# A change to a kernel

A Trainium2 kernel in raw Bass. Each change is traced through the code before it is run; then its result is given, and at the end why.

## The inputs

The reference program's inputs, by name, type and shape:

~~~text
x: float32 [16, 256, 128]
ctx_1024: float32 [16, 64, 128]
L0_xattn_Wq: float32 [128, 128]
L0_xattn_bq: float32 [128]
L0_xattn_Wk: float32 [128, 128]
L0_xattn_bk: float32 [128]
L0_xattn_Wv: float32 [128, 128]
L0_xattn_bv: float32 [128]
L0_xattn_Wo: float32 [128, 128]
L0_xattn_bo: float32 [128]
L0_ffn_Wr: float32 [128, 8]
L0_ffn_br: float32 [8]
L0_ffn_W1: float32 [8, 128, 512]
L0_ffn_b1: float32 [8, 512]
L0_ffn_W2: float32 [8, 512, 128]
L0_ffn_b2: float32 [8, 128]
~~~

## The kernel

This version passes the check below. Parts that the changes do not touch are left out, as marked.

~~~python
import numpy as np
import concourse.bass as bass
from concourse import mybir
from contextlib import ExitStack
F32 = mybir.dt.float32
F32R = mybir.dt.float32r
U32 = mybir.dt.uint32
ALU = mybir.AluOpType
ACT = mybir.ActivationFunctionType
AX_X = mybir.AxisListType.X
P = 128
HEADS = 16
SLOTS = 4
EPS = 1e-5
_WIDTHS = [("ident", P), ("wq_t", P), ("wk_t", P), ("wr", 8), ("bq_col", 1), ("bk_col", 1), ("head_mask", SLOTS),
           ("half_mask", 2), ("max_rows", 2), ("v_fill", 32), ("wv_t", P), ("wo_t", P),
           ("bv_rep", P), ("bo_row", P), ("br_row", 8)]
COL = {}
_at = 0
for _name, _w in _WIDTHS:
    COL[_name] = (_at, _at + _w)
    _at += _w
CONST_W = _at
FIRST_W = COL["wv_t"][0]
def xattn_moe_kernel(nc, x, ctx_t, consts, experts, out):
    B, TOK, D = x.shape
    KEYS = ctx_t.shape[2]
    QT = TOK // P
    HD = D // HEADS
    FC = 4
    F = FC * P
    NE = experts.shape[0]
    HALF = P // 2
    GROUPS = 4
    PAIRS = HEADS // 2
    SCALE = 1.0 / float(np.sqrt(np.float32(HD)))
    assert D == P and QT == 2 and 2 * KEYS == P and HD == 8 and SLOTS == 4 and B == 16
    with ExitStack() as ctx:
        def sb(name, shape, dt=F32):
            return ctx.enter_context(nc.sbuf_tensor(name, shape, dt))
        def psum(name):
            return ctx.enter_context(nc.psum_tensor(name, [P, 2, TOK], F32))
        def sem(name):
            return ctx.enter_context(nc.semaphore(name))
        QB = 3
# ... lines 46 to 50 left out
        eps_sb = sb("eps_sb", [P, QT])
        zeros = sb("zeros", [P, TOK])
        table_in = sb("table_in", [P, QT])
        stats1 = sb("stats1", [P, 2, QT, 6])
# ... lines 55 to 60 left out
        mv2 = sb("mv2", [P, 2, QT, 2])
        rstd2 = sb("rstd2", [P, 2, QT, 1])
        ve2 = sb("ve2", [P, 2, QT, 1])
        xn1 = sb("xn1", [P, B, QT, D])
        xn1_t = sb("xn1_t", [P, TOK])
        q_parts = sb("q_parts", [P, 2, 2, TOK], F32R)
        q_stack = sb("q_stack", [P, QB, SLOTS, TOK], F32R)
        k_parts = sb("k_parts", [P, 2, B * KEYS], F32R)
        k_stack = sb("k_stack", [P, SLOTS, B * KEYS])
        k_all = sb("k_all", [P, SLOTS, B * KEYS], F32R)
        k_diag = sb("k_diag", [P, SLOTS, B, 2, KEYS], F32R)
        v_all = sb("v_all", [P, B, PAIRS, 2 * HD, 2])
        negmax = sb("negmax", [P, 2, QT, HEADS])
        negmax_t = sb("negmax_t", [HEADS, 2, TOK], F32R)
        probs_t = sb("probs_t", [P, PAIRS, TOK])
        heads_sb = sb("heads_sb", [P, 2, TOK])
        numer = sb("numer", [P, 2, TOK])
        denom = sb("denom", [P, 2, TOK])
        inv_sum = sb("inv_sum", [P, TOK])
        attn_t = sb("attn_t", [P, TOK])
        bo_all = sb("bo_all", [P, D])
        x_bo = sb("x_bo", [P, 2, QT, D])
        x1 = sb("x1", [P, 3, QT, D])
        x1_b2 = sb("x1_b2", [P, QT, D])
        xn2 = sb("xn2", [P, 2, QT, D])
        xn2_t = sb("xn2_t", [P, 2, TOK])
        tok_sum = sb("tok_sum", [P, 2])
        route = sb("route", [1, NE])
        route_top = sb("route_top", [1, 8])
        expert_id = sb("expert_id", [1, 2, 8], U32)
        EW = F + FC + F + D
        ew = sb("ew", [P, 2, EW])
        hid_t = sb("hid_t", [P, FC, TOK])
        y_sb = sb("y_sb", [P, 2, QT, D])
        bank_a, bank_b, bank_c, bank_d, bank_e, bank_f, bank_g, bank_q = [psum(f"bank_{k}") for k in "abcdefgq"]
        MAX_BANK = [bank_a, bank_b, bank_c, bank_d]
        SCORE_BANK = [bank_e, bank_f, bank_a, bank_b]
        UP_BANK = [bank_c, bank_d]
        def const(name):
            a, b = COL[name]
            return cst[:, a:b]
        def const_col(name, k):
            a = COL[name][0] + k
            return cst[:, a:a + 1]
        def b1_of(par, c):
            return ew[:, par, F + c:F + c + 1]
        def w2_of(par, c):
            return ew[:, par, F + FC + c * D:F + FC + (c + 1) * D]
        def b2_of(par):
            return ew[:, par, F + FC + F:EW]
        def flat(bank):
            return bank.rearrange("p a t -> p (a t)")
        XLOADS = [0, 1, 2, 4, 10, B]
        PIECE = 4
        CLOADS = [0, 4, 8, B]
        STATS_AT = {-3: (0,), -2: (1,), 0: (2, 3), 1: (4, 5), 2: (6, 7), **{t: (t + 5,) for t in range(3, B - 5)}}
        SCALE_AT = {-3: ((0, 1),), -2: ((1, 2),), 0: ((2, 3),), 1: ((3, 4),), 2: ((4, 6),), 3: ((6, 8),),
                    **{t: ((t + 4, t + 5),) for t in range(4, B - 4)}}
        XN_AT = {1: (3,), 2: (4,), 3: (5,), 4: (6, 7), **{t: (t + 3,) for t in range(5, B - 3)}}
        LATE = 1
        ENDING = 2
        V_AT = {1: 1, 2: 2, 3: 3}
        FILLERS = {1: 2, 2: 1, 3: 1, 4: 2}
        RAMP = 5
        def late(n):
            return n < LATE
        def ending(n):
            return n >= ENDING
        ON_DVE = 2
# ... lines 130 to 134 left out
        max_in = [sem(f"max_in{k}") for k in range(QB)]
# ... lines 136 to 148 left out
        st1_done = sem("st1_done")
        max_done = sem("max_done")
        qlo_done = sem("qlo_done")
        inv_done = sem("inv_done")
# ... lines 153 to 164 left out
        qhi_done = sem("qhi_done")
        maxt_done = sem("maxt_done")
        hid_done = sem("hid_done")
        exp_done = sem("exp_done")
        heads_out = sem("heads_out")
        xn2t_done = sem("xn2t_done")
        k_proj = sem("k_proj")
        v_proj = sem("v_proj")
        bv_proj = sem("bv_proj")
        tr1_done = sem("tr1_done")
        q_proj = sem("q_proj")
        smax_done = sem("smax_done")
        tmax_done = sem("tmax_done")
        s_done = sem("s_done")
        pv_done = sem("pv_done")
        o_proj = sem("o_proj")
        tr2_done = sem("tr2_done")
        logit_done = sem("logit_done")
        up_done = sem("up_done")
        down_done = sem("down_done")
        zeros_set = sem("zeros_set")
        half_set = sem("half_set")
        kzero_pool = sem("kzero_pool")
        nm1_done = sem("nm1_done")
        shift1_done = sem("shift1_done")
        kdiag_done = sem("kdiag_done")
        vfill_done = sem("vfill_done")
        ve1_done = sem("ve1_done")
        rstd1_done = sem("rstd1_done")
        ve2_done = sem("ve2_done")
        rstd2_done = sem("rstd2_done")
        xn2_done = sem("xn2_done")
        attn_done = sem("attn_done")
        xbo_done = sem("xbo_done")
        x1b2_done = sem("x1b2_done")
        STEPS = range(-3, B + 6)
        def maxt_bank(n):
            return bank_d if n < RAMP else bank_f
        def live(n):
            return 0 <= n < B
        KGROUPS = [(0, PIECE), (PIECE, 2 * PIECE), (2 * PIECE, B)]
        def k_bank(g):
            return flat(bank_f) if g == 2 else bank_g[:, 1, :]
        def k_cols(g):
            return slice(KGROUPS[g][0] * KEYS, KGROUPS[g][1] * KEYS)
        def v_bank(c):
            return bank_g[:, c // 3, :]
        def cols_of(c):
            return slice(c * PIECE * KEYS, (c + 1) * PIECE * KEYS)
        block = ctx.enter_context(nc.Block())
        @block.sync
        def _(sp):
            def load_x(k):
                a, b = XLOADS[k], XLOADS[k + 1]
                sp.dma_start(x_sb[:, a:b], x[a:b].rearrange("b (p q) d -> p b q d", q=QT)).then_inc(x_in[k], 16)
# ... lines 220 to 223 left out
            def stack_k(g):
                cols = k_cols(g)
                if g == 0:
                    sp.wait_ge(kzero_dve, 1)
                else:
                    sp.wait_ge(kzero_pool, 1)
                sp.wait_ge(khi_done, g + 1)
                for row in range(2):
                    sp.dma_start(k_stack[row::4, :, cols], k_parts[:, 0, cols].bitcast(F32)
                                 ).then_inc(kstack_in[g], 16)
                sp.wait_ge(klo_done, g + 1)
                sp.dma_start(k_stack[2::4, :, cols], k_parts[:, 1, cols].bitcast(F32)).then_inc(kstack_in[g], 16)
            def stack_q_high(n):
                buf = n % QB
                sp.wait_ge(qhi_done, n + 1)
                if n <= 1:
                    sp.wait_ge(qzero_done, n + 1)
                if n == 2:
                    sp.wait_ge(qzero_pool, 1)
                if n >= QB:
                    sp.wait_ge(s_done, GROUPS * (n - QB + 1))
                for row in (0, 2):
                    sp.dma_start(q_stack[row::4, buf].bitcast(F32), q_parts[:, n % 2, 0, :].bitcast(F32)
                                 ).then_inc(qstack_in[buf], 16)
            def stack_q_low(n):
                buf = n % QB
                sp.wait_ge(qlo_done, n + 1)
                sp.dma_start(q_stack[1::4, buf].bitcast(F32), q_parts[:, n % 2, 1, :].bitcast(F32)
                             ).then_inc(qstack_in[buf], 16)
            def stack_max(n):
                buf = n % QB
                sp.wait_ge(maxt_done, n + 1)
                if n >= QB:
                    sp.wait_ge(s_done, GROUPS * (n - QB + 1))
                sp.dma_start(q_stack[3::32, buf].bitcast(F32), negmax_t[:, n % 2, :].bitcast(F32)
                             ).then_inc(max_in[buf], 16)
            def split_heads(n):
                sp.wait_ge(heads_out, n + 1)
                if n >= 2:
                    sp.wait_ge(inv_done, n - 1)
                sp.dma_start(denom[:, n % 2], heads_sb[1::2]).then_inc(denom_in, 16)
                if n >= 2:
                    sp.wait_ge(attn_done, n - 1)
                sp.dma_start(numer[:, n % 2], heads_sb[0::2]).then_inc(numer_in, 16)
            def load_expert(n):
                par = n % 2
                sp.wait_ge(id_done, n + 1)
                if n >= 2:
                    sp.wait_ge(down_done, n - 1)
                    sp.wait_ge(x1b2_done, n - 1)
                e = sp.value_load(expert_id[0:1, par, 0:1], min_val=0, max_val=NE - 1)
                for a, b, landed in ((0, F + FC, up_in), (F + FC, EW, down_in)):
                    sp.dma_start(ew[:, par, a:b], experts[bass.ds(e, 1), :, a:b].rearrange("o p c -> p (o c)")
                                 ).then_inc(landed[par], 16)
            def store_y(n):
                par = n % 2
                sp.wait_ge(y_done, n + 1)
                sp.dma_start(out[n:n + 1].rearrange("b (p q) d -> p (b q d)", q=QT),
                             y_sb[:, par].rearrange("p q d -> p (q d)")).then_inc(y_out[par], 16)
            for t in STEPS:
                if live(t - 6):
                    store_y(t - 6)
                if live(t - 2):
                    split_heads(t - 2)
                if live(t + 1) and t < RAMP:
                    stack_q_high(t + 1)
                if live(t - 4) and not late(t - 4):
                    load_expert(t - 4)
                if live(t):
                    stack_max(t)
                if live(t + 1) and t >= RAMP:
                    stack_q_high(t + 1)
                if live(t + 1):
# ... lines 297 to 312 left out
        def _(pool):
# ... lines 314 to 318 left out
            def zero_q():
                nc.gpsimd.memset(q_stack[:, 2].bitcast(F32), 0.0).then_inc(qzero_pool, 1)
            def scale1(a, b):
                group = slice(a, b)
                def like(c):
                    return c[:].unsqueeze(1).unsqueeze(3).to_broadcast([P, b - a, QT, 1])
# ... lines 325 to 351 left out
            def diag_k(c, h):
                some = slice(PIECE * c, PIECE * (c + 1))
                pool.wait_ge(kstack_in[min(c, 2)], 16 * 3)
                nc.gpsimd.tensor_scalar(k_diag[:, :, some, h, :],
                                        k_stack[:, :, cols_of(c)].rearrange("p s (b k) -> p s b k", k=KEYS),
                                        const_col("half_mask", h), const_col("max_rows", h), ALU.mult, ALU.add
                                        ).then_inc(kdiag_done, 1)
            def fill_v(c):
                mine = v_all[:, PIECE * c:PIECE * (c + 1)].rearrange("p b c r k -> p (b c) (r k)")
                nc.gpsimd.tensor_copy(mine, const("v_fill").unsqueeze(1).to_broadcast([P, PIECE * PAIRS, 32])
                                      ).then_inc(vfill_done, 1)
            def add_bo(n):
                if n == 0:
                    pool.wait_ge(bo_done, 1)
                if n >= 2:
                    pool.wait_ge(x1_done, n - 1)
                nc.gpsimd.tensor_tensor(x_bo[:, n % 2], x_sb[:, n],
                                        bo_all[:].unsqueeze(1).to_broadcast([P, QT, D]), ALU.add
                                        ).then_inc(xbo_done, 1)
            def normalise_heads(n):
                pool.wait_ge(inv_done, n + 1)
                pool.wait_ge(numer_in, 16 * (n + 1))
                if n >= 1:
                    pool.wait_ge(o_proj, n)
                nc.gpsimd.tensor_tensor(attn_t[:], numer[:, n % 2], inv_sum[:], ALU.mult).then_inc(attn_done, 1)
            def add_b2(n):
                par = n % 2
                pool.wait_ge(down_in[par], 16 * (n // 2 + 1))
                if n >= 1:
                    pool.wait_ge(y_done, n)
                nc.gpsimd.tensor_tensor(x1_b2[:], x1[:, n % 3], b2_of(par).unsqueeze(1).to_broadcast([P, QT, D]),
                                        ALU.add).then_inc(x1b2_done, 1)
# ... lines 384 to 414 left out
        def _(act):
            act.dma_start(cst[:, 0:FIRST_W], consts[:, 0:FIRST_W]).then_inc(cst_in[0], 16)
            act.dma_start(cst[:, FIRST_W:], consts[:, FIRST_W:]).then_inc(cst_in[1], 16)
            for k in (1, 2):
                some = slice(CLOADS[k], CLOADS[k + 1])
                act.dma_start(ctx_sb[:, some], ctx_t[some].rearrange("b p k -> p b k")).then_inc(ctx_in[k], 16)
            act.wait_ge(half_set, 1)
            nc.scalar.activation(table_in[:], minus_half[:], ACT.Exp)
            def high_k(g):
                act.wait_ge(k_proj, g + 1)
                nc.scalar.activation(k_parts[:, 0, k_cols(g)], k_bank(g), ACT.Identity, bias=const("bk_col")
                                     ).then_inc(khi_done, 1)
            def place_k(c, slots):
                act.wait_ge(khi_done, min(c, 2) + 1)
                for m in slots:
                    nc.scalar.activation(k_all[:, m, cols_of(c)], k_parts[:, 0, cols_of(c)].bitcast(F32), ACT.Copy,
                                         scale=const_col("head_mask", m)).then_inc(kall_act, 1)
            def v_of(c):
                act.wait_ge(v_proj, c + 1)
                act.wait_ge(vfill_done, c + 1)
                for h in range(2):
                    rows = slice(HALF * h, HALF * (h + 1))
                    mine = v_all[rows, PIECE * c:PIECE * (c + 1)].rearrange("p b c r k -> p (b c) r k")
                    nc.scalar.copy(mine[:, :, HD * h:HD * (h + 1), 0],
                                   v_bank(c)[rows].rearrange("p (c d) -> p c d", d=HD)).then_inc(v_act, 1)
            def normalise_x(n):
                act.wait_ge(shift1_done, n + 1 - ON_DVE)
                for q in range(QT):
                    nc.scalar.activation(xn1[:, n, q, :], x_sb[:, n, q, :], ACT.Identity, bias=shift1[:, n, q, :],
                                         scale=rstd1[:, n, q, :]).then_inc(xn1_act, 1)
            def high_q(n):
                par = n % 2
                act.wait_ge(q_proj, n + 1)
                if n >= 2:
                    act.wait_ge(qstack_in[(n - 2) % QB], 48 * ((n - 2) // QB + 1))
                    act.wait_ge(smax_done, n - 1)
                nc.scalar.activation(q_parts[:, par, 0, :], bank_q[:, 1, :], ACT.Identity,
                                     bias=const("bq_col")).then_inc(qhi_done, 1)
            def exp_group(n, g):
                act.wait_ge(s_done, GROUPS * n + g + 1)
                if g == 0 and n >= 1:
                    act.wait_ge(pv_done, n)
                nc.scalar.activation(probs_t[:, 2 * g:2 * g + 2, :], SCORE_BANK[g][:], ACT.Exp,
                                     scale=SCALE).then_inc(exp_done, 1)
            def copy_heads(n):
                act.wait_ge(pv_done, n + 1)
                if n >= 1:
                    act.wait_ge(numer_in, 16 * n)
                    act.wait_ge(denom_in, 16 * n)
                nc.scalar.copy(heads_sb[:], bank_g[:]).then_inc(heads_out, 1)
            def xn2_transposed(n):
                par = n % 2
                act.wait_ge(tr2_done, n + 1)
                if n >= 2:
                    act.wait_ge(up_done, 2 * (n - 1))
                    act.wait_ge(logit_done, n - 1)
                nc.scalar.activation(xn2_t[:, par, :], bank_f[:, 0, :], ACT.Identity,
                                     accum_out=tok_sum[:, par:par + 1]).then_inc(xn2t_done, 1)
            def max_transposed(n):
                par = n % 2
                act.wait_ge(tmax_done, n + 1)
                if n >= 2:
                    act.wait_ge(max_in[(n - 2) % QB], 16 * ((n - 2) // QB + 1))
                nc.scalar.copy(negmax_t[:, par, :], maxt_bank(n)[0:HEADS, 0, :]).then_inc(maxt_done, 1)
            def xn1_transposed(n):
                act.wait_ge(tr1_done, n + 1)
                if n >= 1:
                    act.wait_ge(q_proj, n)
                nc.scalar.copy(xn1_t[:], bank_e[:, 0, :]).then_inc(xn1t_done, 1)
            def relu(n, half):
                par = n % 2
                if half == 0:
                    act.wait_ge(up_in[par], 16 * (n // 2 + 1))
                    if n >= 1:
                        act.wait_ge(down_done, n)
                for c in (2 * half, 2 * half + 1):
                    act.wait_ge(up_done, 2 * n + half + 1)
                    nc.scalar.activation(hid_t[:, c, :], UP_BANK[half][:, c % 2, :], ACT.Relu,
                                         bias=b1_of(par, c)).then_inc(hid_done, 1)
            for t in STEPS:
# ... lines 495 to 499 left out
                if live(t - 2):
                    copy_heads(t - 2)
                if live(t + 1) and t < RAMP:
                    xn1_transposed(t + 1)
                    high_q(t + 1)
                if t == 0:
                    high_k(1)
                if live(t - 4) and late(t - 4):
                    xn2_transposed(t - 4)
                if live(t - 1):
                    exp_group(t - 1, 0)
                    exp_group(t - 1, 1)
                if live(t) and t < RAMP:
                    max_transposed(t)
                if live(t - 1):
                    exp_group(t - 1, 2)
                    exp_group(t - 1, 3)
                if t == 0:
                    v_of(0)
                    normalise_x(2)
                    high_k(2)
                    place_k(1, range(SLOTS))
                if t in V_AT:
                    v_of(V_AT[t])
                if live(t + 1) and t >= RAMP:
                    high_q(t + 1)
                if live(t - 5):
                    relu(t - 5, 0)
                    if live(t):
                        max_transposed(t)
                    relu(t - 5, 1)
                for n in XN_AT.get(t, ()):
                    normalise_x(n)
                if live(t + 2) and t >= RAMP - 1:
                    xn1_transposed(t + 2)
                if t in (5, 6):
                    place_k(2, (2 * t - 10, 2 * t - 9))
                if t in (7, 8):
                    place_k(3, (2 * t - 14, 2 * t - 13))
                if live(t - 3) and ending(t - 3):
                    xn2_transposed(t - 3)
        @block.tensor
        def _(pe):
            ident = const("ident")
            def keep_busy(bank, times):
                for _ in range(times):
                    nc.tensor.matmul(bank[:, 1, :], zeros[:, 0:P], zeros[:], start=True, stop=True)
            pe.wait_ge(zeros_set, 1)
            keep_busy(bank_f, 4)
            pe.wait_ge(cst_in[0], 16)
            def project_k(g):
                pe.wait_ge(ctx_in[g], 16)
                if g == 1:
                    pe.wait_ge(klo_done, 1)
                if g == 2:
                    pe.wait_ge(bo_done, 1)
                nc.tensor.matmul(k_bank(g), const("wk_t"), ctx_sb[:, KGROUPS[g][0]:KGROUPS[g][1]],
                                 start=True, stop=True).then_inc(k_proj, 1)
            def project_v(c):
                if c == 0:
                    pe.wait_ge(cst_in[1], 16)
                    pe.wait_ge(klo_done, 2)
                if c == 1:
                    pe.wait_ge(klo_done, 2)
                    pe.wait_ge(v_act, 2)
                if c >= 2:
                    pe.wait_ge(heads_out, c - 1)
                if c == 3:
                    pe.wait_ge(x1_done, 1)
                for k in range(PIECE):
                    for h in range(2):
                        mm = nc.tensor.matmul(v_bank(c)[HALF * h:HALF * (h + 1), k * HALF:(k + 1) * HALF],
                                              ctx_sb[:, PIECE * c + k, :], const("wv_t")[:, HALF * h:HALF * (h + 1)],
                                              start=True, stop=True, tile_position=(0, HALF * h))
                mm.then_inc(v_proj, 1)
            def project_bv():
                pe.wait_ge(cst_in[1], 16)
                nc.tensor.matmul(bank_f[:, 0, 0:P], const("bv_rep"), const("wo_t"), start=True, stop=True
                                 ).then_inc(bv_proj, 1)
            def scores_for_max(n):
                par = n % 2
                pe.wait_ge(qhi_done, n + 1)
                pe.wait_ge(kall_dve, 1)
                pe.wait_ge(kall_act, 4 * (n // PIECE) + 1)
                if n >= 1:
                    pe.wait_ge(max_done, 4 * n)
                if 1 <= n <= RAMP:
                    pe.wait_ge(maxt_done, n)
                if n >= 2:
                    pe.wait_ge(exp_done, GROUPS * (n - 1))
                if n >= 6:
                    pe.wait_ge(hid_done, 4 * (n - 5))
                for q in range(QT):
                    for tile in range(4):
                        rows = slice(32 * tile, 32 * (tile + 1))
                        mm = nc.tensor.matmul(MAX_BANK[tile][:, q, :], q_parts[rows, par, 0, q * P:(q + 1) * P],
                                              k_all[rows, :, n * KEYS:(n + 1) * KEYS], start=True, stop=True,
                                              tile_position=(32 * tile, 0))
                mm.then_inc(smax_done, 1)
            def heads_product(n):
                if live(n - 4):
                    pe.wait_ge(y_done, n - 3)
                elif live(n - 2):
                    pe.wait_ge(x1_done, n - 1)
                if n >= 1:
# ... lines 605 to 607 left out
                if n in (1, 2):
                    pe.wait_ge(v_act, 4 + 2 * n)
                pe.wait_ge(exp_done, GROUPS * (n + 1))
                for c in range(PAIRS):
                    tile, a = c % 4, c // 4
                    mm = nc.tensor.matmul(bank_g[32 * tile:32 * (tile + 1), a, :],
                                          v_all[:, n, c].rearrange("p r k -> p (r k)"), probs_t[:, c, :],
                                          start=True, stop=True, tile_position=(0, 32 * tile))
                mm.then_inc(pv_done, 1)
            def logits(n):
                par = n % 2
                pe.wait_ge(xn2t_done, n + 1)
                if late(n) and n + 4 < RAMP:
                    pe.wait_ge(qlo_done, n + 6)
                elif live(n + 4):
                    pe.wait_ge(qlo_done, n + 5)
                if n >= 1:
                    pe.wait_ge(route_done, n)
                nc.tensor.matmul(bank_q[0:1, 0, 0:NE], tok_sum[:, par:par + 1], const("wr"),
                                 start=True, stop=True).then_inc(logit_done, 1)
            def scores_t(n):
                buf = n % QB
                pe.wait_ge(qstack_in[buf], 48 * (n // QB + 1))
                pe.wait_ge(max_in[buf], 16 * (n // QB + 1))
                if n < 3 * PIECE:
                    pe.wait_ge(kdiag_done, 2 * (n // PIECE + 1))
                else:
                    pe.wait_ge(kdiag_done, 8)
                if n == 0:
                    pe.wait_ge(klo_done, 3)
                pe.wait_ge(xn1t_done, min(n + 3, B))
                for shalf in range(2):
                    if shalf == 0 and n >= 3:
                        pe.wait_ge(xn2t_done, n - 2)
                    if shalf == 1 and live(n + 1):
                        pe.wait_ge(max_done, 4 * (n + 1) + 2)
                    for low in range(2):
                        for i in range(2):
                            rows = slice(HALF * i, HALF * (i + 1))
                            slot = 2 * shalf + low
                            mm = nc.tensor.matmul(SCORE_BANK[2 * shalf + i][:, low, :],
                                                  k_diag[rows, slot, n].rearrange("p h k -> p (h k)"),
                                                  q_stack[rows, buf, slot, :], start=True, stop=True)
                            if low == 1:
                                mm.then_inc(s_done, 1)
            def project_o(n):
                pe.wait_ge(attn_done, n + 1)
                if live(n + 1):
                    pe.wait_ge(heads_out, n + 2)
                elif live(n - 3):
                    pe.wait_ge(y_done, n - 2)
                for q in range(QT):
                    mm = nc.tensor.matmul(bank_g[:, 0, q * P:(q + 1) * P], attn_t[:, q * P:(q + 1) * P],
                                          const("wo_t"), start=True, stop=True)
                mm.then_inc(o_proj, 1)
            def project_q(n):
                pe.wait_ge(xn1t_done, n + 1)
                if n >= 1:
                    pe.wait_ge(qlo_done, n)
                if n <= RAMP:
                    if live(n - 6):
                        pe.wait_ge(route_done, n - 5)
                elif live(n - 5):
                    pe.wait_ge(route_done, n - 4)
                nc.tensor.matmul(bank_q[:, 1, :], const("wq_t"), xn1_t[:], start=True, stop=True
                                 ).then_inc(q_proj, 1)
            def transpose_max(n):
                par = n % 2
                pe.wait_ge(max_done, 4 * (n + 1))
                if n >= RAMP:
                    pe.wait_ge(exp_done, GROUPS * (n - 1) + 2)
                for q in range(QT):
                    mm = nc.tensor.transpose(maxt_bank(n)[0:HEADS, 0, q * P:(q + 1) * P], negmax[:, par, q, :], ident)
                mm.then_inc(tmax_done, 1)
            def up(n, half):
                par = n % 2
                if half == 0:
                    pe.wait_ge(up_in[par], 16 * (n // 2 + 1))
                if live(n + 5):
                    pe.wait_ge(max_done, 4 * (n + 5) + 3 + half)
                elif n >= 1:
                    pe.wait_ge(hid_done, 4 * (n - 1) + 2 * half + 2)
                for c in (2 * half, 2 * half + 1):
                    mm = nc.tensor.matmul(UP_BANK[half][:, c % 2, :], ew[:, par, c * P:(c + 1) * P],
                                          xn2_t[:, par, :], start=True, stop=True)
                mm.then_inc(up_done, 1)
            def transpose1(n):
                if n < ON_DVE:
                    pe.wait_ge(xn1_dve, QT * (n + 1))
                else:
                    pe.wait_ge(xn1_act, QT * (n + 1 - ON_DVE))
                if live(n - 3):
                    pe.wait_ge(exp_done, GROUPS * (n - 3) + 1)
                if n >= 1:
                    pe.wait_ge(xn1t_done, n)
                for q in range(QT):
                    mm = nc.tensor.transpose(bank_e[:, 0, q * P:(q + 1) * P], xn1[:, n, q, :], ident)
                mm.then_inc(tr1_done, 1)
            def down(n, half):
                par = n % 2
                if half == 0:
                    pe.wait_ge(down_in[par], 16 * (n // 2 + 1))
                    if live(n + 2):
                        pe.wait_ge(x1_done, n + 3)
                    elif n >= 1:
                        pe.wait_ge(y_done, n)
                pe.wait_ge(hid_done, 4 * n + 2 * half + 2)
                for c in (2 * half, 2 * half + 1):
                    for q in range(QT):
                        mm = nc.tensor.matmul(bank_g[:, 0, q * P:(q + 1) * P], hid_t[:, c, q * P:(q + 1) * P],
                                              w2_of(par, c), start=(c == 0 and q == 0), stop=(c == FC - 1),
                                              skip_group_check=True)
                if half == 1:
                    mm.then_inc(down_done, 1)
            def transpose2(n):
                par = n % 2
                pe.wait_ge(xn2_done, QT * (n + 1))
                if live(n + 3) and n + 3 >= RAMP:
                    pe.wait_ge(maxt_done, n + 4)
                elif live(n + 2):
                    pe.wait_ge(exp_done, GROUPS * (n + 2) + 2)
                else:
                    pe.wait_ge(xn2t_done, n)
                for q in range(QT):
                    mm = nc.tensor.transpose(bank_f[:, 0, q * P:(q + 1) * P], xn2[:, par, q, :], ident)
                mm.then_inc(tr2_done, 1)
            for t in STEPS:
                if t == -2:
                    project_k(0)
                    keep_busy(bank_f, 2)
                if live(t):
                    scores_for_max(t)
# ... lines 740 to 743 left out
                if t == 0:
                    keep_busy(bank_e, 1)
                if live(t + 1) and t < RAMP:
                    transpose1(t + 1)
                    if 2 <= t < RAMP - 1:
                        keep_busy(bank_f, 1)
                    project_q(t + 1)
                if t == -1:
                    project_bv()
                if t == 0:
                    project_k(1)
                if t == 3:
                    project_o(0)
                if live(t - 4) and late(t - 4):
                    transpose2(t - 4)
                if live(t - 4) and not late(t - 4):
                    logits(t - 4)
                if live(t - 1):
                    scores_t(t - 1)
                if t == 0:
                    keep_busy(bank_e, 2)
                if live(t) and t < RAMP:
                    transpose_max(t)
                if t == 0:
                    project_v(0)
                    project_k(2)
                if t in V_AT:
                    project_v(V_AT[t])
                if live(t - 3) and t > 3:
                    project_o(t - 3)
                if t in FILLERS:
                    keep_busy(bank_c, FILLERS[t])
                if live(t - 4) and late(t - 4):
                    logits(t - 4)
                if live(t + 1) and t >= RAMP:
                    project_q(t + 1)
                if live(t - 5):
                    up(t - 5, 0)
                    if live(t):
                        transpose_max(t)
                    up(t - 5, 1)
                if live(t + 2) and t >= RAMP - 1:
                    transpose1(t + 2)
                if live(t - 5):
                    down(t - 5, 0)
                    down(t - 5, 1)
                if live(t - 3) and ending(t - 3):
                    transpose2(t - 3)
        @block.vector
        def _(dve):
            nc.vector.memset(k_stack[:, :, 0:4 * KEYS], 0.0).then_inc(kzero_dve, 1)
            nc.vector.memset(q_stack[:, 0].bitcast(F32), 0.0).then_inc(qzero_done, 1)
            def low_k(g):
                dve.wait_ge(khi_done, g + 1)
                nc.vector.scalar_tensor_tensor(
                    out=k_parts[:, 1, k_cols(g)], in0=k_bank(g), scalar=const("bk_col"),
                    in1=k_parts[:, 0, k_cols(g)].bitcast(F32), op0=ALU.add, op1=ALU.subtract).then_inc(klo_done, 1)
            def place_k():
                dve.wait_ge(khi_done, 1)
                for m in range(3):
                    st = nc.vector.tensor_scalar(k_all[:, m, cols_of(0)], k_parts[:, 0, cols_of(0)].bitcast(F32),
                                                 const_col("head_mask", m), None, ALU.mult)
                st.then_inc(kall_dve, 1)
            def add_bias_rows():
                dve.wait_ge(bv_proj, 1)
                nc.vector.tensor_tensor(bo_all[:], bank_f[:, 0, 0:P], const("bo_row"), ALU.add).then_inc(bo_done, 1)
            def normalise_x(n):
                dve.wait_ge(rstd1_done, n + 1)
                for q in range(QT):
                    nc.vector.tensor_scalar(xn1[:, n, q, :], x_sb[:, n, q, :], mv1[:, n, q, 0:1],
                                            rstd1[:, n, q, :], ALU.subtract, ALU.mult).then_inc(xn1_dve, 1)
            def add_y(n):
                par = n % 2
                dve.wait_ge(down_done, n + 1)
                dve.wait_ge(x1b2_done, n + 1)
                if n >= 2:
                    dve.wait_ge(y_out[par], 16 * (n // 2))
                nc.vector.tensor_tensor(y_sb[:, par], bank_g[:, 0, :].rearrange("p (q d) -> p q d", q=QT),
                                        x1_b2[:], ALU.add).then_inc(y_done, 1)
            def reduce_max(n, tiles):
                par = n % 2
                if tiles[0] == 0:
                    dve.wait_ge(smax_done, n + 1)
                    if n >= 2:
                        dve.wait_ge(tmax_done, n - 1)
                for tile in tiles:
                    nc.vector.tensor_reduce(negmax[:, par, :, SLOTS * tile:SLOTS * (tile + 1)],
                                            MAX_BANK[tile][:].rearrange("p q (s k) -> p q s k", k=KEYS),
                                            AX_X, ALU.max, negate=True).then_inc(max_done, 1)
            def route_logits(n):
                dve.wait_ge(logit_done, n + 1)
                if n >= 1:
                    dve.wait_ge(id_done, n)
                nc.vector.scalar_tensor_tensor(out=route[:], in0=bank_q[0:1, 0, 0:NE], scalar=1.0 / TOK,
                                               in1=const("br_row")[0:1], op0=ALU.mult, op1=ALU.add
                                               ).then_inc(route_done, 1)
            def route_best(n):
                dve.wait_ge(route_done, n + 1)
                nc.vector.max(route_top[:], route[:]).then_inc(top_done, 1)
                dve.wait_ge(top_done, n + 1)
                if n >= 2:
                    dve.wait_ge(up_in[n % 2], 16 * (n // 2))
                nc.vector.max_index(expert_id[:, n % 2, :], route_top[:], route[:]).then_inc(id_done, 1)
            def add_x1(n):
                par = n % 2
                dve.wait_ge(o_proj, n + 1)
                dve.wait_ge(xbo_done, n + 1)
                if n >= 3:
                    dve.wait_ge(x1b2_done, n - 2)
                nc.vector.tensor_tensor(x1[:, n % 3], bank_g[:, 0, :].rearrange("p (q d) -> p q d", q=QT),
                                        x_bo[:, par], ALU.add).then_inc(x1_done, 1)
            def stats2_of(n):
                par = n % 2
                dve.wait_ge(x1_done, n + 1)
                for q in range(QT):
                    st = nc.vector.bn_stats(stats2[:, par, q, :], x1[:, n % 3, q, :])
                st.then_inc(st2_raw, 1)
                dve.wait_ge(st2_raw, n + 1)
                if n >= 2:
                    dve.wait_ge(xn2_done, QT * (n - 1))
                for q in range(QT):
                    st = nc.vector.bn_aggr(mv2[:, par, q, :], stats2[:, par, q, :])
                st.then_inc(st2_done, 1)
            def stats1_of(n):
                par = n % 2
                for k, first in enumerate(XLOADS[:-1]):
                    if n == first:
                        dve.wait_ge(x_in[k], 16)
                for q in range(QT):
                    st = nc.vector.bn_stats(stats1[:, par, q, :], x_sb[:, n, q, :])
                st.then_inc(st1_raw, 1)
                dve.wait_ge(st1_raw, n + 1)
                for q in range(QT):
                    st = nc.vector.bn_aggr(mv1[:, n, q, :], stats1[:, par, q, :])
                st.then_inc(st1_done, 1)
            def low_q(n):
                par = n % 2
                dve.wait_ge(qhi_done, n + 1)
                if n >= 2:
                    dve.wait_ge(qstack_in[(n - 2) % QB], 48 * ((n - 2) // QB + 1))
                nc.vector.scalar_tensor_tensor(
                    out=q_parts[:, par, 1, :], in0=bank_q[:, 1, :], scalar=const("bq_col"),
                    in1=q_parts[:, par, 0, :].bitcast(F32), op0=ALU.add, op1=ALU.subtract
                ).then_inc(qlo_done, 1)
            def invert_sums(n):
                dve.wait_ge(denom_in, 16 * (n + 1))
                if n >= 1:
                    dve.wait_ge(attn_done, n)
                nc.vector.reciprocal(inv_sum[:], denom[:, n % 2]).then_inc(inv_done, 1)
            for t in STEPS:
                if t == -2:
                    normalise_x(0)
                    dve.wait_ge(cst_in[0], 16)
                    place_k()
                if t == -1:
                    low_k(0)
                    normalise_x(1)
                if live(t - 6):
                    add_y(t - 6)
                if live(t):
                    reduce_max(t, (0, 1))
                if live(t - 4) and not late(t - 4):
                    route_logits(t - 4)
                if t == 1:
                    low_k(2)
                if live(t):
                    reduce_max(t, (2, 3))
                if live(t - 4) and not late(t - 4):
                    route_best(t - 4)
                if live(t + 1) and 0 <= t < RAMP:
                    low_q(t + 1)
                if t == 0:
                    low_k(1)
                    nc.vector.memset(q_stack[:, 1].bitcast(F32), 0.0).then_inc(qzero_done, 1)
                if live(t - 3):
                    add_x1(t - 3)
                    stats2_of(t - 3)
                if live(t - 4) and late(t - 4):
                    route_logits(t - 4)
                    route_best(t - 4)
                if live(t + 1) and t >= RAMP:
                    low_q(t + 1)
                for n in STATS_AT.get(t, ()):
                    stats1_of(n)
                if t == -1:
                    low_q(0)
                    dve.wait_ge(cst_in[1], 16)
                    add_bias_rows()
                if live(t - 2):
                    invert_sums(t - 2)
_ARGS = ["x", "ctx_t", "consts", "experts"]
def kernel(**inputs):
# ... lines 936 to 939 left out
    B, TOK, D = x.shape
    KEYS = ctx.shape[1]
    W1, W2 = a["L0_ffn_W1"], a["L0_ffn_W2"]
    NE, _, F = W1.shape
    HD = D // HEADS
    f32 = np.float32
    feature = np.arange(D).reshape(2, 2, SLOTS, HD)
    rows_of = feature.transpose(0, 1, 3, 2).reshape(D)
    by_slot = feature.reshape(2, 2, 2, 2, HD)
# ... lines 949 to 975 left out
    ], axis=2)
# ... lines 977 to 979 left out
    for name in _ARGS:
        v = np.ascontiguousarray(arrays[name])
        in_map[f"in_{name}"] = v
        args.append(nc.dram_tensor(f"in_{name}", v.shape, mybir.dt.from_np(v.dtype), kind="ExternalInput").ap())
    args.append(nc.dram_tensor("out_y", x.shape, F32, kind="ExternalOutput").ap())
# ... lines 985 to 988 left out
~~~

## The check

Each version is built for the chip and then run in the instruction-level simulator with its race detector on. The run must end, and the outputs must be finite and agree with the reference within bounds. A version can fail by a data race, a semaphore race, a deadlock, NaN or inf, wrong values, a read of memory that it has not written, or a refusal by the build. The simulator fills memory that was never written with NaN and refuses most reads of bytes that still belong to an earlier tile.

## Change 1, to the kernel above

~~~diff
--- before.py
+++ after.py
@@ -70,8 +70,8 @@
         k_all = sb("k_all", [P, SLOTS, B * KEYS], F32R)
         k_diag = sb("k_diag", [P, SLOTS, B, 2, KEYS], F32R)
         v_all = sb("v_all", [P, B, PAIRS, 2 * HD, 2])
-        negmax = sb("negmax", [P, 2, QT, HEADS])
-        negmax_t = sb("negmax_t", [HEADS, 2, TOK], F32R)
+        negmax = sb("negmax", [P, 2, HEADS, QT])
+        negmax_t = sb("negmax_t", [2 * HEADS, 2, P])
         probs_t = sb("probs_t", [P, PAIRS, TOK])
         heads_sb = sb("heads_sb", [P, 2, TOK])
         numer = sb("numer", [P, 2, TOK])
@@ -174,7 +174,6 @@
         tr1_done = sem("tr1_done")
         q_proj = sem("q_proj")
         smax_done = sem("smax_done")
-        tmax_done = sem("tmax_done")
         s_done = sem("s_done")
         pv_done = sem("pv_done")
         o_proj = sem("o_proj")
@@ -198,8 +197,6 @@
         xbo_done = sem("xbo_done")
         x1b2_done = sem("x1b2_done")
         STEPS = range(-3, B + 6)
-        def maxt_bank(n):
-            return bank_d if n < RAMP else bank_f
         def live(n):
             return 0 <= n < B
         KGROUPS = [(0, PIECE), (PIECE, 2 * PIECE), (2 * PIECE, B)]
@@ -255,8 +252,8 @@
                 sp.wait_ge(maxt_done, n + 1)
                 if n >= QB:
                     sp.wait_ge(s_done, GROUPS * (n - QB + 1))
-                sp.dma_start(q_stack[3::32, buf].bitcast(F32), negmax_t[:, n % 2, :].bitcast(F32)
-                             ).then_inc(max_in[buf], 16)
+                sp.dma_start(q_stack[3::32, buf].rearrange("p s (q t) -> p (s q) t", q=QT).bitcast(F32),
+                             negmax_t[:, n % 2, :]).then_inc(max_in[buf], 16)
             def split_heads(n):
                 sp.wait_ge(heads_out, n + 1)
                 if n >= 2:
@@ -470,12 +467,6 @@
                     act.wait_ge(logit_done, n - 1)
                 nc.scalar.activation(xn2_t[:, par, :], bank_f[:, 0, :], ACT.Identity,
                                      accum_out=tok_sum[:, par:par + 1]).then_inc(xn2t_done, 1)
-            def max_transposed(n):
-                par = n % 2
-                act.wait_ge(tmax_done, n + 1)
-                if n >= 2:
-                    act.wait_ge(max_in[(n - 2) % QB], 16 * ((n - 2) // QB + 1))
-                nc.scalar.copy(negmax_t[:, par, :], maxt_bank(n)[0:HEADS, 0, :]).then_inc(maxt_done, 1)
             def xn1_transposed(n):
                 act.wait_ge(tr1_done, n + 1)
                 if n >= 1:
@@ -509,8 +500,6 @@
                 if live(t - 1):
                     exp_group(t - 1, 0)
                     exp_group(t - 1, 1)
-                if live(t) and t < RAMP:
-                    max_transposed(t)
                 if live(t - 1):
                     exp_group(t - 1, 2)
                     exp_group(t - 1, 3)
@@ -525,8 +514,6 @@
                     high_q(t + 1)
                 if live(t - 5):
                     relu(t - 5, 0)
-                    if live(t):
-                        max_transposed(t)
                     relu(t - 5, 1)
                 for n in XN_AT.get(t, ()):
                     normalise_x(n)
@@ -583,8 +570,6 @@
                 pe.wait_ge(kall_act, 4 * (n // PIECE) + 1)
                 if n >= 1:
                     pe.wait_ge(max_done, 4 * n)
-                if 1 <= n <= RAMP:
-                    pe.wait_ge(maxt_done, n)
                 if n >= 2:
                     pe.wait_ge(exp_done, GROUPS * (n - 1))
                 if n >= 6:
@@ -671,14 +656,6 @@
                     pe.wait_ge(route_done, n - 4)
                 nc.tensor.matmul(bank_q[:, 1, :], const("wq_t"), xn1_t[:], start=True, stop=True
                                  ).then_inc(q_proj, 1)
-            def transpose_max(n):
-                par = n % 2
-                pe.wait_ge(max_done, 4 * (n + 1))
-                if n >= RAMP:
-                    pe.wait_ge(exp_done, GROUPS * (n - 1) + 2)
-                for q in range(QT):
-                    mm = nc.tensor.transpose(maxt_bank(n)[0:HEADS, 0, q * P:(q + 1) * P], negmax[:, par, q, :], ident)
-                mm.then_inc(tmax_done, 1)
             def up(n, half):
                 par = n % 2
                 if half == 0:
@@ -722,9 +699,7 @@
             def transpose2(n):
                 par = n % 2
                 pe.wait_ge(xn2_done, QT * (n + 1))
-                if live(n + 3) and n + 3 >= RAMP:
-                    pe.wait_ge(maxt_done, n + 4)
-                elif live(n + 2):
+                if live(n + 2):
                     pe.wait_ge(exp_done, GROUPS * (n + 2) + 2)
                 else:
                     pe.wait_ge(xn2t_done, n)
@@ -762,8 +737,6 @@
                     scores_t(t - 1)
                 if t == 0:
                     keep_busy(bank_e, 2)
-                if live(t) and t < RAMP:
-                    transpose_max(t)
                 if t == 0:
                     project_v(0)
                     project_k(2)
@@ -779,8 +752,6 @@
                     project_q(t + 1)
                 if live(t - 5):
                     up(t - 5, 0)
-                    if live(t):
-                        transpose_max(t)
                     up(t - 5, 1)
                 if live(t + 2) and t >= RAMP - 1:
                     transpose1(t + 2)
@@ -825,11 +796,20 @@
                 if tiles[0] == 0:
                     dve.wait_ge(smax_done, n + 1)
                     if n >= 2:
-                        dve.wait_ge(tmax_done, n - 1)
+                        dve.wait_ge(maxt_done, n - 1)
                 for tile in tiles:
-                    nc.vector.tensor_reduce(negmax[:, par, :, SLOTS * tile:SLOTS * (tile + 1)],
+                    nc.vector.tensor_reduce(negmax[:, par, SLOTS * tile:SLOTS * (tile + 1)].rearrange("p s q -> p q s"),
                                             MAX_BANK[tile][:].rearrange("p q (s k) -> p q s k", k=KEYS),
                                             AX_X, ALU.max, negate=True).then_inc(max_done, 1)
+            def transpose_max(n):
+                par = n % 2
+                dve.wait_ge(max_done, 4 * (n + 1))
+                if n >= 2:
+                    dve.wait_ge(max_in[(n - 2) % QB], 16 * ((n - 2) // QB + 1))
+                for b in range(P // 32):
+                    rows = slice(32 * b, 32 * (b + 1))
+                    tr = nc.vector.transpose(negmax_t[:, par, rows], negmax[rows, par].rearrange("p h q -> p (h q)"))
+                tr.then_inc(maxt_done, 1)
             def route_logits(n):
                 dve.wait_ge(logit_done, n + 1)
                 if n >= 1:
@@ -910,6 +890,8 @@
                     reduce_max(t, (2, 3))
                 if live(t - 4) and not late(t - 4):
                     route_best(t - 4)
+                if live(t):
+                    transpose_max(t)
                 if live(t + 1) and 0 <= t < RAMP:
                     low_q(t + 1)
                 if t == 0:
~~~

### Trace

1. The diff in order.
- `negmax` becomes `[P, 2, HEADS, QT]`; `negmax_t` becomes `[32, 2, 128]` F32.
- `tmax_done` and `maxt_bank` (bank_d, bank_f) go.
- `stack_max` reshapes its target as `p (s q) t`.
- ACT `max_transposed` and its calls go.
- `scores_for_max` loses `maxt_done >= n` for n = 1..5.
- PE `transpose_max`, both calls and its waits go.
- `transpose2` waits on `exp_done` where it waited on `maxt_done`.
- `reduce_max` waits on `maxt_done` and writes a strided view.
- DVE gains `transpose_max`, called after `reduce_max(t, (2, 3))` and `route_best`.

2. Are the layouts consistent? `tensor_reduce` reads [P, q, s, k] = [128, 2, 4, 64] and writes `negmax[:, par, 4*tile:4*tile+4]` viewed as p q s, [128, 2, 4]. Column h*2+q holds head h, half q. Each DVE transpose takes [32, 32] at partitions 32b and writes `negmax_t[:, par, 32b:32b+32]`, so partition h*2+q holds tokens p = 0..127. The DMA target is [4, 8, 128] with row order 8*tile + 2*s + q = 2*(4*tile + s) + q, and the source is [32, 128] in the same order. Head 5, q 1 is source row 11; the target gives tile 1, s 1, q 1, also 11. The values land correctly.

3. Is the new transpose legal? The Trainium skill's VectorE page gives DVE transposes as 32×32 blocks from SBUF to SBUF, which is this shape. It has one input, so the two-input quadrant hang does not arise. `negmax_t` no longer holds an F32R rounding, but `q_stack` was already written through `.bitcast(F32)` by DMA, and a maximum is a common shift for numerator and denominator. All 32 partitions and 128 columns are written before the DMA reads them.

4. Are the new semaphores sound? For n = 0, `max_done >= 4` covers four reductions; the last transpose brings `maxt_done` to 1. For n = 2, `reduce_max` waits `maxt_done >= 1`, closing reuse of `negmax` parity 0, and `transpose_max` waits `max_in[0] >= 16`. For n = 5 it waits `max_in[0] >= 32` (n-2 = 3, buffer 0), and for n = 15 `max_in[1] >= 80` (13 // 3 + 1 = 5). The next DMA on the same `max_in` needs a later `maxt_done`, so no foreign increment can meet the wait.

5. Can it deadlock? DVE at step n waits for SP's `stack_max(n-2)`. SP at step n-2 needs `id_done` for n-6, which DVE issues in `route_best` at step n-2, and `s_done` for n-5. Both lie earlier in DVE and PE order. At t = 0 and 1 `transpose_max` has no DMA wait. No cycle appears in the printed lines.

6. Do the altered PSUM waits leave bank_f and bank_d open? bank_d and bank_f no longer receive transposed maxima, so the dropped `maxt_done` wait in `scores_for_max` guarded an access now gone; `max_done >= 4*n` still guards banks a to d. `transpose2(n)` at n = 2 waits `exp_done >= 18`, covering group 1 of n+2 = 4, the last reader of bank_f. `scores_t(15)` has no `live(n + 1)` wait, but `max_in[0] >= 96` implies `maxt_done >= 16` and so `max_done >= 64`, closing banks a and b.

7. What else did PE's `max_done >= 4 * (n + 1)` order? It stood in `transpose_max(t)` for t < 5, ahead of `keep_busy(bank_c, FILLERS[t])` with `FILLERS = {1: 2, 2: 1, 3: 1, 4: 2}`. `keep_busy` has no wait and writes `bank[:, 1, :]`, all 128 partitions. bank_c is `MAX_BANK[2]`, read by `reduce_max(t, (2, 3))`, whose tile 2 raises `max_done` to 4t+3. Is that read still ordered before the filler?

8. Step t = 1. PE runs `scores_for_max(1)`, writing bank_c. Later `scores_t(0)` waits `klo_done >= 3` and `max_done >= 4*1 + 2 = 6`: tiles 0 and 1 of n = 1 only. Then `project_v(1)` waits `klo_done >= 2` and `v_act >= 2`, both satisfied by work that precedes tile 2 of n = 1. Next is `keep_busy(bank_c, 2)`. DVE order is tiles 0 and 1, `low_k(2)` (raising `klo_done` to 3), then tile 2 (raising `max_done` to 7). No printed PE wait requires 7. The filler write and the DVE read of bank_c are unordered.

9. Could another wait close it transitively? `xn1t_done >= 3` and `kdiag_done >= 2` do not depend on tile 2. `max_in[0] >= 16` depends on `maxt_done` 1, from n = 0. `qstack_in[0] >= 48` concerns n = 0. At t = 1 nothing printed closes the pair.

10. The other trips. At t = 2, `scores_t(1)` waits `max_done >= 10` and `project_v(2)` waits `heads_out >= 1`; tile 2 raises it to 11, so this is open too. At t = 3, `project_v(3)` waits `x1_done >= 1`, which DVE raises in `add_x1(0)` after `reduce_max(3, (2, 3))`, so that trip is ordered. At t = 4, `scores_t(3)` waits 18, and `project_o(1)` waits `attn_done >= 2` and `heads_out >= 3`, neither following tile 2 of n = 4 (19); open again. Lines 740 to 743 and part of `heads_product` are left out and are not guessed at; at steps 1, 2 and 4 the printed path shows no closing wait.

11. How does the machine treat the overlap? [2, 256] fp32 is 2 KiB, one bank. The Trainium skill's PSUM page says that a TensorE write and a VectorE read of one bank and quadrant at the same time raise a collision. The filler's zeros would also overwrite half of the maxima's source, though the result is only a softmax shift, so the visible fault is the ordering.

12. Do later steps suffer likewise? `up(n, 0)` waits `max_done >= 4*(n+5)+3` before bank_c and `up(n, 1)` waits +4 before bank_d. These carry their own guards.

13. Weighing: layouts, the new DVE transposes and the DMA counts hold. The removed PE wait also guarded the bank_c filler, first met at t = 1 against tile 2 of n = 1. The forecast is a data race on bank_c reported between the `keep_busy` matmul and the DVE `tensor_reduce`.

Verdict before the run: it fails with a data race (chance of passing: 6 in 100).

### Result

The version failed with a data race.

~~~text
PsumBankConflict: PSUM bank conflict (core 0): PE WRITE(bank_c) and the earlier DVE READ(bank_c) both use PSUM bank 2, partitions 0-31, and nothing orders them: the earlier instruction is DVE instruction #43 and engine PE is only synchronized with DVE instructions through #42.
Prior Instruction I-3069 : DVE TensorReduce out=[dt.float32@negmax_set+48:[[64, 128], [1, 2], [2, 4]]] in=[dt.float32@bank_c_set:[[512, 128], [64, 8], [1, 64]]] op=AluOpType.max axis=AxisListType.X negate=True  update:S[max_done]++1
Current Instruction I-1797 :  PE Matmult out=[dt.float32@bank_c_set+256:[[512, 128], [1, 256]]] in=[dt.float32@zeros_set:[[256, 128], [1, 256]], dt.float32@zeros_set:[[256, 128], [1, 128]]] start_tensor_calc=True stop_tensor_calc=True tile_size=(128, 128) tile_position=(0, 0) 
~~~

## Trying a fix

Steps 7 and 8 found this: the PE write at `bank_c_set+256` is the filler, and the DVE read into `negmax_set+48` is parity 1, tile 2, raising `max_done` to 7 at t = 1. Every filler needs `max_done >= 4 * t + 3`, so one wait at its call serves all.

~~~diff
--- before.py
+++ after.py
@@ -746,4 +746,5 @@
                     project_o(t - 3)
                 if t in FILLERS:
+                    pe.wait_ge(max_done, 4 * t + 3)
                     keep_busy(bank_c, FILLERS[t])
                 if live(t - 4) and late(t - 4):
~~~

Tile 2 of step t raises `max_done` to 4t + 3, so waits of 7, 11, 15 and 19 order all four fillers after their bank_c reads. The removed wait stood earlier and asked for 4t + 4, so a new PE deadlock is improbable. What remains is a hidden fault among the new DVE transposes, the strided maxima or the left-out lines; the printed counts and layouts hold, which favours a pass. Chance of passing: 88 in 100.

The patched version passed the check.

The pass confirms that ordering the four fillers after tile 2 of their step clears the check, with the new layout and DVE transposes kept; the patched version was not run on a chip. The patch cures the fault. At t = 3 the wait adds no order, since `project_v(3)` already waits for `x1_done >= 1`. The waits at t = 2 and t = 4 were not tested alone.

## Why change 1 failed

Two engines that use one PSUM bank and quadrant need an order between them, by the message and by the Trainium skill's PSUM page. In the passing kernel, `max_done >= 4 * (n + 1)` in PE `transpose_max(t)` gave `keep_busy` that order. Change 1 moved the transpose to DVE and removed this PE wait, so at t = 1 the filler's write to bank_c had no order after the tile 2 `tensor_reduce`. By that page an overlap on a chip raises a collision error and mostly gives the reader wrong data.

The trace in hindsight. The forecast was right, and steps 7 and 8 decided it. The failing run settles t = 1 only: the openings at t = 2 and t = 4 were not run as separate failures, and step 10 rests partly on left-out lines, as it says. The patched version keeps the new layout, the DVE transposes and the changed `transpose2` wait, so its pass answers the doubts of steps 2 to 6 for the simulator, not for the chip.

To carry over. When work moves off an engine's queue, list each wait removed with it and recheck every later instruction on that queue that relied on it and whose remaining waits do not give the same order, including dummy matmuls that write a shared PSUM bank.
